# Second dense product of each layer reworked from single blocks to pairs of blocks, with a three-slot activation ring, full-bank PSUM outputs and a four-slot ring for the residual reload of x

A Trainium2 kernel in raw Bass, reviewed for correctness before it was run.

## The reference

~~~python
import numpy as np
import jax
import jax.numpy as jnp
def _softmax(x, axis=-1):
    return jax.nn.softmax(x, axis=axis)
def _gelu(x):
    return jax.nn.gelu(x, approximate=True)
def _silu(x):
    return jax.nn.silu(x)
def _sigmoid(x):
    return jax.nn.sigmoid(x)
def _layernorm(x, axis=-1, eps=1e-05):
    m = jnp.mean(x, axis=axis, keepdims=True)
    v = jnp.var(x, axis=axis, keepdims=True)
    return (x - m) / jnp.sqrt(v + eps)
def _scatter_add(tgt, idx, src, axis=0):
    return tgt.at[idx].add(src)
def _segment_sum(src, seg, n):
    return jax.ops.segment_sum(src, seg, n)
kernel_name = 'mk_gnn_preln_d1_gnn_r8_a946c1'
def setup_inputs(seed: int=0):
    np.random.seed(seed)
    _w = jnp.asarray
    def _rec_inputs():
        import jax
        import jax.numpy as jnp
        _gk = jax.random.key(seed)
        x = -0.0002117 + 1 * jax.random.normal(jax.random.fold_in(_gk, 1), (12500, 256), jnp.float32)
        _s = jax.random.randint(jax.random.fold_in(_gk, 2), (100000,), 0, 12500, jnp.int32)
        _d = jax.random.randint(jax.random.fold_in(_gk, 3), (100000,), 0, 12500, jnp.int32)
        _loop = jnp.arange(12500, dtype=jnp.int32)
        src = jnp.concatenate([_s, _d, _loop])
        dst = jnp.concatenate([_d, _s, _loop])
        _o = jnp.argsort(dst, stable=True)
        src = src[_o]
        dst = dst[_o]
        return (x, src, dst)
    x, src, dst = _rec_inputs()
    def _L0_gnn_setup():
        import jax, jax.numpy as jnp
        import numpy as np
        N = 12500
        E = 200000
        D = 256
        BN_EPS = 1e-05
        def _batchnorm(x, gamma, beta):
            mu = jnp.mean(x, axis=0)
            var = jnp.var(x, axis=0)
            return (x - mu) * jax.lax.rsqrt(var + BN_EPS) * gamma + beta
        def _gin_conv(x, src, dst, n, W1, b1, gamma, beta, W2, b2):
            agg = jax.ops.segment_sum(x[src], dst, num_segments=n)
            h = x + agg
            h = jax.nn.relu(_batchnorm(h @ W1 + b1, gamma, beta))
            return jax.nn.relu(h @ W2 + b2)
        key = jax.random.key(seed)
        ks = jax.random.split(key, 8)
        x = jax.random.normal(ks[0], (N, D), dtype=jnp.float32)
        edge_index = jax.random.randint(ks[1], (2, E), 0, N, dtype=jnp.int64)
        s = 0.02
        inp = {'x': x, 'edge_index': edge_index, 'g0': jnp.ones((D,), jnp.float32), 'b0': jnp.zeros((D,), jnp.float32), 'W1a': jax.random.normal(ks[2], (D, D), jnp.float32) * s, 'b1a': jnp.zeros((D,), jnp.float32), 'g1': jnp.ones((D,), jnp.float32), 'bt1': jnp.zeros((D,), jnp.float32), 'W1b': jax.random.normal(ks[3], (D, D), jnp.float32) * s, 'b1b': jnp.zeros((D,), jnp.float32), 'W2a': jax.random.normal(ks[4], (D, D), jnp.float32) * s, 'b2a': jnp.zeros((D,), jnp.float32), 'g2': jnp.ones((D,), jnp.float32), 'bt2': jnp.zeros((D,), jnp.float32), 'W2b': jax.random.normal(ks[5], (D, D), jnp.float32) * s, 'b2b': jnp.zeros((D,), jnp.float32)}
        return inp
    _L0_gnn_all = _L0_gnn_setup()
    _L0_gnn_in = {k: v for k, v in _L0_gnn_all.items() if k in ('g0', 'b0', 'W1a', 'b1a', 'g1', 'bt1', 'W1b', 'b1b', 'W2a', 'b2a', 'g2', 'bt2', 'W2b', 'b2b')}
    del _L0_gnn_all
    return {'x': x, 'src': src, 'dst': dst, 'L0_gnn_g0': _L0_gnn_in['g0'], 'L0_gnn_b0': _L0_gnn_in['b0'], 'L0_gnn_W1a': _L0_gnn_in['W1a'], 'L0_gnn_b1a': _L0_gnn_in['b1a'], 'L0_gnn_g1': _L0_gnn_in['g1'], 'L0_gnn_bt1': _L0_gnn_in['bt1'], 'L0_gnn_W1b': _L0_gnn_in['W1b'], 'L0_gnn_b1b': _L0_gnn_in['b1b'], 'L0_gnn_W2a': _L0_gnn_in['W2a'], 'L0_gnn_b2a': _L0_gnn_in['b2a'], 'L0_gnn_g2': _L0_gnn_in['g2'], 'L0_gnn_bt2': _L0_gnn_in['bt2'], 'L0_gnn_W2b': _L0_gnn_in['W2b'], 'L0_gnn_b2b': _L0_gnn_in['b2b']}
def reference(x, src, dst, L0_gnn_g0, L0_gnn_b0, L0_gnn_W1a, L0_gnn_b1a, L0_gnn_g1, L0_gnn_bt1, L0_gnn_W1b, L0_gnn_b1b, L0_gnn_W2a, L0_gnn_b2a, L0_gnn_g2, L0_gnn_bt2, L0_gnn_W2b, L0_gnn_b2b):
    import jax
    import jax.numpy as jnp
    def _L0_gnn_ref(x, edge_index, g0, b0, W1a, b1a, g1, bt1, W1b, b1b, W2a, b2a, g2, bt2, W2b, b2b):
        import jax, jax.numpy as jnp
        import numpy as np
        N = 12500
        E = 200000
        D = 256
        BN_EPS = 1e-05
        def _batchnorm(x, gamma, beta):
            mu = jnp.mean(x, axis=0)
            var = jnp.var(x, axis=0)
            return (x - mu) * jax.lax.rsqrt(var + BN_EPS) * gamma + beta
        def _gin_conv(x, src, dst, n, W1, b1, gamma, beta, W2, b2):
            agg = jax.ops.segment_sum(x[src], dst, num_segments=n)
            h = x + agg
            h = jax.nn.relu(_batchnorm(h @ W1 + b1, gamma, beta))
            return jax.nn.relu(h @ W2 + b2)
        n = x.shape[0]
        src, dst = (edge_index[0], edge_index[1])
        h = _batchnorm(x, g0, b0)
        h = _gin_conv(h, src, dst, n, W1a, b1a, g1, bt1, W1b, b1b)
        h = jax.nn.relu(h)
        h = _gin_conv(h, src, dst, n, W2a, b2a, g2, bt2, W2b, b2b)
        return jax.nn.relu(h)
    edge_index = jnp.stack([src, dst])
    h = jnp.maximum(_layernorm(x, axis=-1), 0.0)
    x = x + _L0_gnn_ref(h, edge_index, L0_gnn_g0, L0_gnn_b0, L0_gnn_W1a, L0_gnn_b1a, L0_gnn_g1, L0_gnn_bt1, L0_gnn_W1b, L0_gnn_b1b, L0_gnn_W2a, L0_gnn_b2a, L0_gnn_g2, L0_gnn_bt2, L0_gnn_W2b, L0_gnn_b2b)
    return x
_drawn_inputs = setup_inputs
def setup_inputs(seed=0):
    import zlib
    import numpy as np
    out = dict(_drawn_inputs(seed))
    spreads = {'L0_gnn_g0': (1.0, 0.2),
     'L0_gnn_b0': (0.0, 0.636),
     'L0_gnn_b1a': (0.0, 2.0),
     'L0_gnn_g1': (1.0, 0.536),
     'L0_gnn_bt1': (0.0, 0.516),
     'L0_gnn_b1b': (0.0, 0.1),
     'L0_gnn_b2a': (0.0, 2.0),
     'L0_gnn_g2': (1.0, 0.2),
     'L0_gnn_bt2': (0.0, 0.532),
     'L0_gnn_b2b': (0.0, 0.1)}
    factors = {}
    for name, (base, spread) in spreads.items():
        noise = np.random.default_rng([zlib.crc32(name.encode()), seed]).standard_normal(out[name].shape)
        drawn = base * np.exp(spread * noise) if base else spread * noise
        out[name] = jnp.asarray(drawn.astype(out[name].dtype))
    for name, factor in factors.items():
        out[name] = (out[name] * factor).astype(out[name].dtype)
    return out
~~~

## The kernel before

This version passed the check below.

Parts that the change does not touch are left out, as marked.

~~~python
import math
from contextlib import ExitStack
import concourse.bass as bass
from concourse import mybir
P = 128
N = 12500
D = 256
E = 212500
KC = D // P
LN_EPS = 1e-5
BN_EPS = 1e-5
NB = (N + P - 1) // P
NPAD = NB * P
LAST = N - (NB - 1) * P
CH = 7
NCH = NB // CH
LB = NCH // 2
NPAIR = NB // 2
PB = 4
DP = 260
PITCH = NB + 2
NPOS = P * PITCH
STRIDES = (4, 5)
TABLE = (1 + len(STRIDES)) * NPOS + 8
LR = 1932
NR = (E + LR - 1) // LR
TAIL = E - (NR - 1) * LR
SORT = 2048
GIVEN = 16 * P
RAW = GIVEN // P
ROWS_OF = [4, 4, 3, 2, 2, 2, 1, 1, 1]
T = len(ROWS_OF)
NT = T * NR
PAIRED = {0: (2, 3), 1: (2, 3), 2: (1, 2), 4: (0, 1), 5: (0, 1), 3: (1,)}
CODED = list(PAIRED)
HOT_AT = {0: 0, 1: 2, 2: 4, 4: 6, 5: 8, 3: 10}
FIRST_AT = {0: 11, 1: 12, 2: 13, 3: 14, 6: 15, 7: 16, 8: 17}
UNITS = 18
PRODUCTS = [([(0, FIRST_AT[t])] if t in FIRST_AT else []) + [(d, HOT_AT[t] + i) for i, d in enumerate(PAIRED.get(t, ()))]
            for t in range(T)]
LAST_PAIRED = max(CODED) + 1
SINGLE = 7
PAIR = 5
SLOT_OVER = [(2 * P, -2.0 ** (32 * 6 - 127)), (3 * P, -2.0 ** (32 * 3 - 127)), (LAST_PAIRED * P, 2.0 ** (32 * 6 - 127))]
SLOT_UNDER = [(2 * P - 1, -2.0 ** (32 * 3 - 127)), (4 * P - 1, 0.0)]
UP = 512
PAD_SRC = 1000 * P + P - 1
SRC_CAP = 13500
REMOVED = float(2 ** 22)
DROPPED = float(2 ** 126)
WHOLE = 1.5 * 2 ** 23
LN_VAR_AT = (12, 47)
LN_REST_AT = (20, 50)
NODES_PER_ROW = LR * N / E
NODE_TOL = 60
LEAST = [g * NODES_PER_ROW - NODE_TOL for g in range(NR)]
BLOCK_END = [max(g for g in range(NR) if LEAST[g] < P * (b + 1)) for b in range(NB)]
BLOCKS_AFTER = [[b for b in range(NB) if BLOCK_END[b] == g] for g in range(NR)]
BLOCKS_REACHED = [min(NB, int(LEAST[g] + 2 * NODE_TOL) // P + 2) for g in range(NR)]
RING = 38
TILE_AT, TILE_BEFORE = [], []
def place_tiles():
    at, holder = 0, [None] * RING
    for k in range(2 * NT):
        n = ROWS_OF[k % T]
        if at + n > RING:
            at = 0
        TILE_AT.append(at)
        TILE_BEFORE.append(max([h for h in holder[at:at + n] if h is not None], default=None))
        holder[at:at + n] = [k] * n
        at += n
place_tiles()
LANDINGS = 24
BN_EARLY = max(b for b in range(NB) if BLOCK_END[b - 1] + 4 <= NR - 4)
LAST_PIECES = [(0, 3), (3, 5), (5, 6), (6, 7)]
AT_ONCE = 4
TAKES = NR * RAW // AT_ONCE
QUARTER = 64
assert NB % (2 * CH) == 0 and TAIL < LR and NR < P and RAW % AT_ONCE == 0
assert all(max(b for b in TILE_BEFORE[:k + 1] if b is not None) >= k - LANDINGS for k in range(LANDINGS, 2 * NT))
assert BLOCK_END[0] >= 1 and len(BLOCKS_AFTER[NR - 1]) == 2 and max(len(x) for x in BLOCKS_AFTER[:NR - 1]) == 1
assert NB * (QUARTER + 1) <= RING * DP and 4 * SORT <= RING * DP and 2 * CH * D <= RING * DP
F32 = mybir.dt.float32
I32 = mybir.dt.int32
I16 = mybir.dt.int16
ALU = mybir.AluOpType
ACT = mybir.ActivationFunctionType
def build(nc, x, src, dst, g0, b0, W1a, b1a, g1, bt1, W1b, b1b, W2a, b2a, g2, bt2, W2b, b2b, out):
    tables = [nc.dram_tensor(f"node_rows_{i}", (TABLE, DP), F32, kind="Internal").ap() for i in range(2)]
    layers = [(W1a, b1a, g1, bt1, W1b, b1b), (W2a, b2a, g2, bt2, W2b, b2b)]
    ctx = ExitStack()
    with ctx:
        def sb(name, shape, dt=F32):
            return ctx.enter_context(nc.sbuf_tensor(name, shape, dt))
        def pb(name, shape):
            return ctx.enter_context(nc.psum_tensor(name, shape, F32))
        def sem(name):
            return ctx.enter_context(nc.semaphore(name))
        acc = sb("acc", [P, (NB + 1) * DP])
        rows = sb("rows", [P, RING * DP])
        dst_rows = rows[:, 0:GIVEN]
        src_rows = rows[:, GIVEN:2 * GIVEN]
        node_steps = rows[:, 2 * GIVEN:2 * GIVEN + LR]
        src_above = rows[:, 3 * GIVEN:3 * GIVEN + LR]
        temps = [rows[:, i * SORT:(i + 1) * SORT] for i in range(4)]
        temp_ints = [rows[:, :].bitcast(I32)[:, i * SORT:(i + 1) * SORT] for i in range(4)]
        gen_sums = rows[:, 0:NB * (QUARTER + 1)].rearrange("p (b f) -> p b f", f=QUARTER + 1)
        work = sb("work", [P, 3 * SORT])
        work_ints = work[:, :].bitcast(I32)
        keys, other, third = [work[:, i * SORT:(i + 1) * SORT] for i in range(3)]
        key_ints, other_ints, third_ints = [work_ints[:, i * SORT:(i + 1) * SORT] for i in range(3)]
        dst_int = third_ints[:, 0:GIVEN]
        src_int = other_ints[:, 0:GIVEN]
        hots = [work[:, i * UNITS * P:(i + 1) * UNITS * P] for i in range(2)]
        act_major = work[:, 0:CH * D].rearrange("p (u k f) -> p u k f", k=KC, f=P)
        pre_relu = work[:, CH * D:(CH + 2) * D].rearrange("p (u f) -> p u f", f=D)
        gen_diag = work[:, 0:AT_ONCE * P]
        gen_hot = work[:, AT_ONCE * P:2 * AT_ONCE * P]
        gen_rows = work[:, 2 * AT_ONCE * P:2 * AT_ONCE * P + AT_ONCE * (QUARTER + 1)].rearrange(
            "p (j f) -> p j f", f=QUARTER + 1)
        gen_cols = work[:, 3 * AT_ONCE * P:3 * AT_ONCE * P + 2 * AT_ONCE]
        src_all = sb("src_all", [P, NT], I32)
        lane_all = sb("lane_all", [P, NT])
        code_all = sb("code_all", [P, NR * len(CODED)])
        src_raw = sb("src_raw", [P, NR * RAW], I16)
        dst_raw = sb("dst_raw", [P, NR * RAW], I16)
        sum_major = sb("sum_major", [P, 2, KC, P])
        iota_row = sb("iota_row", [P, 3 * P])
        part_col = sb("part_col", [P, 1])
        part_place = sb("part_place", [P, 1])
        ident = sb("ident", [P, P])
# ... lines 132 to 225 left out
        transposed = sem("transposed")
        pair_measured = sem("pair_measured")
        sum_transposed = sem("sum_transposed")
        sum_taken = sem("sum_taken")
        z_done = sem("z_done")
        z_kept = sem("z_kept")
        z_measured = sem("z_measured")
        bn_step = sem("bn_step")
        bn_early = sem("bn_early")
        bn_inverted = sem("bn_inverted")
        bn_fold = sem("bn_fold")
        act_ready = sem("act_ready")
        y_done = sem("y_done")
        y_biased = sem("y_biased")
        y_out = sem("y_out")
        x_again = [sem(f"x_again{i}") for i in range(2)]
        out_stored = sem("out_stored")
        def block_of(b):
            return acc[:, bass.ds(b * DP, D)]
        def half_block(b, k):
            return acc[:, bass.ds(b * DP + k * P, P)]
        def chunk_of(c):
            return acc[:, c * (CH * DP):(c + 1) * (CH * DP)].rearrange("p (k f) -> p k f", f=DP)[:, :, 0:D]
        def dram_chunk(dram, c):
            return dram[c * (CH * P):(c + 1) * (CH * P), :].rearrange("(k p) f -> p k f", p=P)
        def short_chunk(dram, sbuf):
            first = (NCH - 1) * CH * P
            cut = first + (CH - 1) * P
            return ((dram[first:cut, :].rearrange("(k p) f -> p k f", p=P), sbuf[:, 0:CH - 1, :]),
                    (dram[cut:N, :], sbuf[0:LAST, CH - 1, :]))
        def x_slot(i):
            return rows[:, i * CH * D:(i + 1) * CH * D].rearrange("p (k f) -> p k f", f=D)
        def at(table, i):
            return table[0:1, bass.ds(i, 1)]
        def tile_rows(k, first, width):
            at_row = (TILE_AT[k] + first) * DP
            return rows[:, at_row:at_row + width]
        def landed(k):
            return 16 * (k // LANDINGS + 1)
        def last_landed(layer, i):
            return landed(max(k for k in range((layer + 1) * NT) if k % LANDINGS == i))
        def by_tile(of, tiles):
            return of[:, :].rearrange("p (g j) -> p j g", j=tiles)
        def bank_tiles(bank):
            return bank[:, :].rearrange("p (j g) -> p j g", g=P)[:, :, 0:NR]
        def places(table, b0, b1):
            return table[0:NPOS, :].rearrange("(p b) f -> p b f", b=PITCH)[:, b0:b1, :]
        def block_rows(b0, b1, step=1):
            return acc[:, :].rearrange("p (b f) -> p b f", f=DP)[:, b0:b1:step, :]
        def strided_places(table, b0, b1):
            for i, stride in enumerate(STRIDES):
# ... lines 277 to 289 left out
        EDGE_PIECES = ((0, 64), (64, NR - 1 - 64), (NR - 1, 1))
        EDGE_DMAS = 2 * len(EDGE_PIECES)
        CONST_DMAS = 6 + 8
        SPARE = sum(1 for _ in spare_places(tables[0]))
        COPY_DMAS = [sum(1 for c in range(NCH) for _ in strided_places(tables[0], c * CH, (c + 1) * CH)),
                     sum(1 for c in range(NCH - 1) for _ in strided_places(tables[0], c * CH, (c + 1) * CH))
                     + sum(1 for a, e in LAST_PIECES for _ in strided_places(tables[0], (NCH - 1) * CH + a, (NCH - 1) * CH + e))]
        TABLE_DMAS = [16 * (NCH + COPY_DMAS[0] + 2 * SPARE), 16 * (2 * NCH - 1 + len(LAST_PIECES) + sum(COPY_DMAS) + 2 * SPARE)]
        BN = 4
        POOL_LOADED = 5
        POOL_SETUP = 8
        SETUP_PLACES = 8
        SETUP_LANES = 23
        SRC_LIST = [(agg_ps[0], 0, 0, 4), (agg_ps[1], 0, 4, 8), (tr_ps[0], 0, 8, T)]
        LANE_LIST = [(tr_ps[0], 1, 8, T), (tr_ps[1], 0, 0, 4), (mm_ps[0], 0, 4, 8)]
        CODE_PLACES = [(set_ps, 0), (set_ps, 1), (set_ps, 2), (set_ps, 3), (mm_ps[1], 0), (mm_ps[1], 1)]
# ... lines 306 to 309 left out
        def _(sp):
            for c in range(2):
                sp.dma_start(chunk_of(c), dram_chunk(x, c)).then_inc(x_loaded[c], 16)
            sp.wait_ge(pool_consts, 1)
            for of, to, width in ((dst, dst_int, LR + 1), (src, src_int, LR)):
                for g, n in EDGE_PIECES:
# ... lines 316 to 318 left out
            for c in range(2, LB):
                sp.dma_start(chunk_of(c), dram_chunk(x, c)).then_inc(x_loaded[c], 16)
            for c in range(LB - 1):
                sp.wait_ge(x_loaded[c], 16)
                sp.dma_start(chunk_of(LB + c), dram_chunk(x, LB + c)).then_inc(x_loaded[c], 16)
            sp.wait_ge(x_loaded[LB - 1], 16)
            for dram, sbuf in short_chunk(x, chunk_of(NCH - 1)):
                sp.dma_start(sbuf, dram).then_inc(x_loaded[LB - 1], 16)
            sp.wait_ge(pool_consts, 2)
            for table in tables:
                for to, of in spare_places(table):
                    sp.dma_start(to, of).then_inc(table_stored, 16)
            def store_rows(t, c, done, count):
                sp.wait_ge(done, count)
                b0, b1 = c * CH, (c + 1) * CH
                sp.dma_start(places(tables[t], b0, b1), block_rows(b0, b1)).then_inc(table_stored, 16)
                for to, of in strided_places(tables[t], b0, b1):
                    sp.dma_start(to, of).then_inc(table_stored, 16)
            def store_last_rows():
                for at_block, end in LAST_PIECES:
                    b0, b1 = (NCH - 1) * CH + at_block, (NCH - 1) * CH + end
                    sp.wait_ge(y_out, b1)
                    sp.dma_start(places(tables[1], b0, b1), block_rows(b0, b1)).then_inc(table_stored, 16)
                    for to, of in strided_places(tables[1], b0, b1):
                        sp.dma_start(to, of).then_inc(table_stored, 16)
            def store_last(dram, sbuf, stored, first):
                for at_block, end in LAST_PIECES:
                    sp.wait_ge(y_out, first + (NCH - 1) * CH + end)
                    rows_of = dram[((NCH - 1) * CH + at_block) * P:min(dram.shape[0], ((NCH - 1) * CH + end) * P), :]
                    if rows_of.shape[0] % P:
                        to, of = rows_of, sbuf[0:LAST, at_block, :]
                    else:
                        to, of = rows_of.rearrange("(k p) f -> p k f", p=P), sbuf[:, at_block:end, :]
                    sp.dma_start(to, of).then_inc(stored, 16)
            for c in range(NCH):
                store_rows(0, c, h_ready, c + 1)
            for i, (wa, _, _, _, wb, bb) in enumerate(layers):
                sp.dma_start(w_a[i][:, :, :], wa.rearrange("(k p) f -> p k f", p=P)).then_inc(consts_loaded, 16)
                sp.dma_start(w_b[i][:, :, :], wb.rearrange("(k p) f -> p k f", p=P)).then_inc(consts_loaded, 16)
                sp.dma_start(bias_b[i][:, :], bb.partition_broadcast(P)).then_inc(consts_loaded, 16)
            for i, v in enumerate((g0, b0, b1a, g1, bt1, b2a, g2, bt2)):
                sp.dma_start(vec[:, i, :], v.rearrange("(k p) -> p k", p=P),
                             allow_slow_non_contiguous=True).then_inc(consts_loaded, 16)
            for c in range(NCH - 1):
                store_rows(1, c, y_out, (c + 1) * CH)
            store_last_rows()
            sp.wait_ge(walks_done, 2)
            def load_again(c):
                sp.dma_start(x_slot(c % 2), dram_chunk(x, c)).then_inc(x_again[c % 2], 16)
            load_again(0)
            load_again(1)
            for c in range(NCH - 1):
                sp.wait_ge(y_out, NB + (c + 1) * CH)
                sp.dma_start(dram_chunk(out, c), chunk_of(c)).then_inc(out_stored, 16)
                if c < NCH - 3:
                    load_again(c + 2)
                if c == NCH - 3:
                    for dram, sbuf in short_chunk(x, x_slot(1)):
                        sp.dma_start(sbuf, dram).then_inc(x_again[1], 16)
            store_last(out, chunk_of(NCH - 1), out_stored, NB)
            sp.wait_ge(out_stored, 16 * (NCH - 1 + len(LAST_PIECES)))
        @block.gpsimd
        def _(pool):
            pool.memset(dst_int, N)
            pool.memset(src_int, PAD_SRC)
            pool.memset(block_of(NB), 0.0)
            pool.memset(block_of(NB - 1), 0.0).then_inc(pool_consts, 1)
            pool.iota(iota_row[:, :], [[1, 3 * P]], base=0, channel_multiplier=0, allow_small_or_imprecise_dtypes=True)
            pool.iota(part_col[:, :], [[1, 1]], base=0, channel_multiplier=1, allow_small_or_imprecise_dtypes=True)
            pool.iota(block_start[:, :], [[P, NB]], base=0, channel_multiplier=0, allow_small_or_imprecise_dtypes=True)
            pool.memset(checks[:, :], 0.0)
            pool.memset(slot_checks[:, :], 0.0)
            pool.memset(ones[:, :], 1.0)
            pool.memset(acc[:, :].rearrange("p (b f) -> p b f", f=DP)[:, :, D:DP], 1.0).then_inc(pool_consts, 1)
            done = 0
            def setup(ins):
# ... lines 395 to 403 left out
            setup(pool.tensor_copy(src_rows, src_int))
            assert done == POOL_LOADED
            pool.wait_ge(pool_setup, done)
            setup(pool.tensor_tensor(node_steps, dst_rows[:, 0:LR], dst_rows[:, 1:LR + 1], ALU.subtract))
            setup(pool.tensor_tensor(src_above, src_rows[:, 0:LR], dst_rows[:, 0:LR], ALU.subtract))
            pool.wait_ge(pool_setup, done)
            setup(pool.tensor_tensor(keys[:, 0:LR], node_steps, node_steps, ALU.mult))
            assert done == POOL_SETUP
            pool.wait_ge(walk_ready, 1)
            freed = 0
            for layer in range(2):
                pool.wait_ge(table_stored, TABLE_DMAS[layer])
                for g in range(NR):
                    for t in range(T):
                        k = layer * NT + g * T + t
                        before = TILE_BEFORE[k]
                        if before is not None and before + 1 > freed:
                            freed = before + 1
                            pool.wait_ge(tiles_done, freed)
                        pool.indirect_dma_start(
                            tile_rows(k, 0, ROWS_OF[t] * DP), None, tables[layer][:, :],
                            bass.IndirectOffsetOnAxis(src_all[:, g * T + t:g * T + t + 1], 0)
                        ).then_inc(tile_landed[k % LANDINGS], 16)
            for i in range(LANDINGS):
                pool.wait_ge(tile_landed[i], last_landed(1, i))
        @block.tensor
        def _(pe):
            pe.sem_inc(y_done, CH)
            pe.sem_inc(sum_transposed, 2)
            pe.wait_ge(setup_done, SETUP_PLACES)
            for of, banks in ((src_rows, raw_ps[0:4]), (dst_rows, raw_ps[4:8])):
                for j in range(RAW):
                    mm = pe.transpose(banks[j // 4][:, (j % 4) * P:(j % 4 + 1) * P], of[:, j * P:(j + 1) * P], ident[:, :])
            mm.then_inc(raw_transposed, 1)
            pe.wait_ge(raw_taken, 1)
            pe.wait_ge(setup_done, SETUP_LANES)
            pe.matmul(agg_ps[0][:, 0:P], ones[:, :], lanes_diag[:, :], start=True, stop=True)
            pe.matmul(agg_ps[0][0:1, P:2 * P], first_block[:, 0:1], ident[:, :], start=True, stop=True
                      ).then_inc(setup_products, 1)
            for b in range(NB):
                pe.wait_ge(h_ready, b // CH + 1)
                for k, bank in enumerate((set_ps, agg_ps[1])):
                    mm = pe.matmul(bank[:, 0:1], half_block(b, k), ones[:, 0:1], start=(b == 0), stop=(b == NB - 1))
            mm.then_inc(bn_summed, 1)
            for q in range(NPAIR):
                if q >= PB:
                    pe.wait_ge(pair_measured, q - PB + 1)
                for u in range(2):
                    for k in range(KC):
                        at_col = (k * 2 + u) * P
                        mm = pe.transpose(pair_ps[q % PB][:, at_col:at_col + P], half_block(2 * q + u, k), ident[:, :])
                mm.then_inc(transposed, 1)
            pe.wait_ge(checks_ready, 1)
            pe.matmul(lane_ps[:, 3 * P:3 * P + 12], ones[:, :], checks[:, :], start=True, stop=True).then_inc(setup_products, 1)
            pe.wait_ge(words_ready, 1)
            pe.wait_ge(pair_measured, NPAIR)
            for of, banks in ((temps[0], SRC_LIST), (temps[1], LANE_LIST)):
                for bank, place, first, end in banks:
# ... lines 462 to 464 left out
            for t, (bank, place) in zip(CODED, CODE_PLACES):
                mm = pe.transpose(bank[:, place * P:(place + 1) * P], temps[2][:, t * P:(t + 1) * P], ident[:, :])
            mm.then_inc(lists_transposed, 1)
            def shift_product():
                pe.wait_ge(consts_loaded, 16 * CONST_DMAS)
                pe.wait_ge(bn_step, BN)
                for k in range(KC):
                    mm = pe.matmul(set_ps[0:1, 0:D], bn_shift[:, k:k + 1], w_a[0][:, k, :], start=(k == 0), stop=(k == KC - 1))
                mm.then_inc(setup_products, 1)
            def walk(layer):
                width = D + 1 if layer == 0 else D
                def sum_row(g, beside=()):
                    pe.wait_ge(onehot_ready, layer * NR + g + 1)
                    hot = hots[g % 2]
                    for t in range(T):
# ... lines 480 to 483 left out
                        for n, (row, unit) in enumerate(PRODUCTS[t]):
                            mm = pe.matmul(agg_ps[g % 2][:, 0:width], hot[:, unit * P:(unit + 1) * P],
                                           tile_rows(k, row, width),
                                           start=(t == 0 and n == 0), stop=(t == T - 1))
                        mm.then_inc(tiles_done, 1)
                def transpose_sum(b, par):
                    pe.wait_ge(sum_taken, b + (layer * NB + 1))
                    for k in range(KC):
                        mm = pe.transpose(tr_ps[par][:, k * P:(k + 1) * P], half_block(b, k), ident[:, :])
                    if layer == 0:
                        mm = pe.matmul(tr_ps[par][0:1, D:D + P], acc[:, b * DP + D:b * DP + D + 1], ident[:, :],
                                       start=True, stop=True)
                    mm.then_inc(sum_transposed, 1)
                def first_product(b, par):
                    pe.wait_ge(sum_taken, b + (layer * NB + 3))
                    pe.wait_ge(z_kept, b + (layer * NB + 1))
                    if layer == 0:
                        pe.wait_ge(setup_done, SETUP_LANES + 1)
                    for o in range(KC):
# ... lines 503 to 507 left out
                        if layer == 0:
                            mm = pe.matmul(to, shift_row[0:1, o * P:(o + 1) * P], degree_row[0:1, par, :], start=False,
                                           stop=last, skip_group_check=True)
                    mm.then_inc(z_done, 1)
                def sum_complete(b):
                    pe.wait_ge(sums_added, 2 * (layer * NR + BLOCK_END[b] + 1))
# ... lines 514 to 537 left out
                with pe.If(pe.value_load(is_general[0:1, 0:1], min_val=0, max_val=1) == 1):
                    pe.sem_inc(tiles_done, NT - 1)
                    if layer == 0:
                        shift_product()
                    pe.wait_ge(self_added, (layer + 1) * NB)
                    for q in range(D // QUARTER):
                        wide = QUARTER + (layer == 0 and q == D // QUARTER - 1)
                        first_take = (layer * (D // QUARTER) + q) * TAKES
                        with pe.Fori(0, TAKES) as take:
                            pe.wait_ge(gen_diag_ready, take + (first_take + 1))
                            pe.matmul(set_ps[:, 0:AT_ONCE * P], ones[:, :], gen_diag, start=True, stop=True
                                      ).then_inc(gen_spread, 1)
                            with pe.Fori(0, NB) as i:
                                pe.wait_ge(gen_hot_ready, take * (2 * NB) + i + (first_take * 2 * NB + 1))
                                for j in range(AT_ONCE):
                                    mm = pe.matmul(agg_ps[0][:, j * (QUARTER + 1):j * (QUARTER + 1) + wide],
                                                   gen_hot[:, j * P:(j + 1) * P], acc[:, bass.ds(i * DP + q * QUARTER, wide)],
                                                   start=True, stop=True)
                                mm.then_inc(gen_done, 1)
                            pe.wait_ge(gen_added, take * (2 * NB) + (first_take * 2 * NB + NB))
                            pe.sem_inc(gen_turns, 1)
                            with pe.Fori(0, NB) as i:
                                pe.wait_ge(gen_hot_ready, take * (2 * NB) + i + (first_take * 2 * NB + NB + 1))
                                for j in range(AT_ONCE):
                                    mm = pe.matmul(agg_ps[0][:, 0:wide], gen_hot[:, j * P:(j + 1) * P], gen_rows[:, j, 0:wide],
                                                   start=(j == 0), stop=(j == AT_ONCE - 1))
                                mm.then_inc(gen_done, 1)
                    pe.wait_ge(gen_summed, (layer + 1) * (D // QUARTER))
                    pe.sem_inc(tiles_done, 1)
                    for b in range(NB):
                        transpose_sum(b, b % 2)
                        first_product(b, b % 2)
            def second_product(layer):
                for b in range(NB):
                    m = layer * NB + b
                    pe.wait_ge(act_ready, m + 1)
                    pe.wait_ge(y_biased, m + 1)
                    for k in range(KC):
                        mm = pe.matmul(mm_ps[b % 2][:, 0:D], act_major[:, b % CH, k, :], w_b[layer][:, k, :],
                                       start=(k == 0), stop=(k == KC - 1))
                    mm.then_inc(y_done, 1)
            pe.wait_ge(walk_ready, 1)
            for layer in range(2):
                walk(layer)
                second_product(layer)
        @block.scalar
        def _(act):
            act.sem_inc(z_kept, 2)
            act.sem_inc(sum_taken, 2)
            def ln_sums(i, k):
                act.wait_ge(x_loaded[k], i * (32 if k == LB - 1 else 16) + 16)
                act.wait_ge(ln_squared, i * LB + max(k - 1, 0))
                first = (i * LB + k) * CH
                for b in range(first, first + CH):
                    ins = act.activation(unread[b % CH], block_of(b), ACT.Copy, accum_out=ln_sum[:, b:b + 1])
                ins.then_inc(ln_summed, 1)
                act.wait_ge(ln_summed, i * LB + k + 1)
                act.activation(ln_less[:, first:first + CH], ln_sum[:, first:first + CH], ACT.Copy, scale=-1.0 / D
                               ).then_inc(ln_centred, 1)
            def ln_squares(i, k):
# ... lines 598 to 600 left out
                for b in range(first, first + CH):
                    ins = act.activation(unread[b % CH], block_of(b), ACT.Square, bias=ln_less[:, b:b + 1],
                                         accum_out=ln_square[:, b:b + 1])
                ins.then_inc(ln_squared, 1)
# ... lines 605 to 608 left out
            def normalize(i):
                act.wait_ge(ln_ready, i + 1)
                for k in range(LB):
                    for u in range(CH):
                        b = (i * LB + k) * CH + u
                        ins = act.activation(block_of(b), block_of(b), ACT.Relu,
                                             bias=ln_bias[:, b:b + 1], scale=ln_scale[:, b:b + 1])
                    ins.then_inc(h_ready, 1)
# ... lines 617 to 643 left out
            act.wait_ge(bn_centred, 1)
            for q in range(NPAIR):
                act.wait_ge(transposed, q + 1)
                if q == 0:
                    act.wait_ge(ln_squared, 2 * LB)
                if q >= 3:
                    act.wait_ge(pair_measured, q - 2)
                width = 2 * P if q < NPAIR - 1 else P + LAST
                for k in range(KC):
                    ins = act.activation(unread[2 * (q % 3) + k][:, 0:width], pair_ps[q % PB][:, k * 2 * P:k * 2 * P + width], ACT.Square,
# ... lines 654 to 659 left out
            ins.then_inc(lists_ready, 1)
            def add_self(layer):
                width = D + 1 if layer == 0 else D
                act.wait_ge(self_ready, 1)
                act.wait_ge(table_stored, TABLE_DMAS[layer])
                for b in range(NB):
                    to = acc[:, b * DP:b * DP + width]
                    act.activation(to, to, ACT.Identity, scale=self_scale[:, 0:1]).then_inc(self_added, 1)
            def dense(layer):
                add_self(layer)
                if layer == 0:
                    bn_root_of(0)
                    act.wait_ge(consts_loaded, 16 * CONST_DMAS)
                bn_root_of(layer + 1)
                act.wait_ge(bn_step, (2 + layer) * BN)
                for b in range(NB):
                    act.wait_ge(y_done, layer * NB + b + 1)
                    for k in range(KC):
                        ins = act.activation(act_major[:, b % CH, k, :], half_block(b, k), ACT.Relu,
                                             bias=bn_shift[:, k:k + 1], scale=bn_scale[:, k:k + 1])
                    ins.then_inc(act_ready, 1)
            dense(0)
            dense(1)
        @block.vector
        def _(dve):
            dve.sem_inc(y_biased, 2)
            def inverse_root(stage, r, half, var, root, before, done):
                if stage == 0:
                    dve.reciprocal(r, root).then_inc(newton_step, 1)
                if stage == 1:
                    dve.wait_ge(newton_step, before + 1)
                    dve.scalar_tensor_tensor(half, var, -0.5, r, ALU.mult, ALU.mult).then_inc(newton_step, 1)
                if stage == 2:
                    dve.wait_ge(newton_step, before + 2)
# ... lines 694 to 947 left out
            def shift_of_h():
                dve.wait_ge(consts_loaded, 16 * CONST_DMAS)
                dve.wait_ge(pair_measured, NPAIR)
                scale_and_shift(0, vec[:, 0, :], vec[:, 1, :])
                dve.wait_ge(setup_products, 3)
# ... lines 953 to 976 left out
            def walk(layer):
# ... lines 978 to 1044 left out
                with dve.If(dve.value_load(is_general[0:1, 0:1], min_val=0, max_val=1) == 1):
# ... lines 1046 to 1050 left out
                    for q in range(D // QUARTER):
                        wide = QUARTER + (layer == 0 and q == D // QUARTER - 1)
                        quarter = layer * (D // QUARTER) + q
                        if quarter:
                            dve.wait_ge(gen_summed, quarter)
                        dve.memset(rows[:, 0:NB * (QUARTER + 1)], 0.0).then_inc(gen_cols_ready, 1)
                        first_take = quarter * TAKES
                        with dve.Fori(0, TAKES) as take:
# ... lines 1059 to 1070 left out
                            with dve.Fori(0, NB) as i:
# ... lines 1072 to 1074 left out
                                dve.wait_ge(gen_done, n + 1)
                                of = agg_ps[0][:, 0:AT_ONCE * (QUARTER + 1)].rearrange("p (j f) -> p j f", f=QUARTER + 1)
                                dve.tensor_tensor(gen_rows[:, :, 0:wide], gen_rows[:, :, 0:wide], of[:, :, 0:wide], ALU.add
                                                  ).then_inc(gen_added, 1)
                                dve.wait_ge(gen_added, n + 1)
                            with dve.Fori(0, NB) as i:
                                n = take * (2 * NB) + i + (first_take * 2 * NB + NB)
                                dve.scalar_tensor_tensor(
                                    gen_hot.rearrange("p (j f) -> p j f", f=P),
                                    gen_cols[:, AT_ONCE:2 * AT_ONCE].unsqueeze(2).to_broadcast([P, AT_ONCE, P]),
                                    block_start[:, bass.ds(i, 1)],
                                    iota_row[:, 0:P].unsqueeze(1).to_broadcast([P, AT_ONCE, P]),
                                    ALU.subtract, ALU.is_equal).then_inc(gen_hot_ready, 1)
                                dve.wait_ge(gen_done, n + 1)
                                to = rows[:, bass.ds(i * (QUARTER + 1), wide)]
                                dve.tensor_tensor(to, to, agg_ps[0][:, 0:wide], ALU.add).then_inc(gen_added, 1)
                                dve.wait_ge(gen_added, n + 1)
                        to = acc[:, 0:NB * DP].rearrange("p (b f) -> p b f", f=DP)[:, :, q * QUARTER:q * QUARTER + wide]
                        dve.tensor_tensor(to, to, gen_sums[:, :, 0:wide], ALU.add).then_inc(gen_summed, 1)
                    dve.wait_ge(gen_summed, (layer + 1) * (D // QUARTER))
                    dve.sem_inc(walks_done, 1)
                    for b in range(NB):
                        take_sum(b)
                        keep_z(b)
                        if b == BN_EARLY - 1:
                            measure_kept(b, place_of(b)).then_inc(bn_early, 1)
                            sum_early()
                        elif b < NB - 1:
                            measure_kept(b, place_of(b))
                dve.wait_ge(z_kept, (layer + 1) * NB + 2)
                measure(lambda k: half_block(NB - 1, k)[:, 0:LAST], place_of(NB - 1)).then_inc(z_measured, 1)
            def dense(layer):
                dve.wait_ge(z_measured, layer + 1)
                scale_and_shift(layer + 1, vec[:, 3 + 3 * layer, :], vec[:, 4 + 3 * layer, :])
                for b in range(NB):
                    par, c, u = b % 2, b // CH, b % CH
                    if layer == 1 and u == 0:
                        dve.wait_ge(x_again[c % 2], 16 * (c // 2 + 1 + (c == NCH - 1)))
                    dve.wait_ge(y_done, layer * NB + b + 1 + CH)
                    dve.tensor_tensor(pre_relu[:, par, :], mm_ps[par][:, 0:D], bias_b[layer][:, :], ALU.add
                                      ).then_inc(y_biased, 1)
                    dve.wait_ge(y_biased, layer * NB + b + 3)
                    if layer == 0:
                        dve.tensor_scalar(block_of(b), pre_relu[:, par, :], 0.0, None, ALU.max).then_inc(y_out, 1)
                    else:
                        dve.scalar_tensor_tensor(block_of(b), pre_relu[:, par, :], 0.0, x_slot(c % 2)[:, u, :],
                                                 ALU.max, ALU.add).then_inc(y_out, 1)
            dve.wait_ge(walk_ready, 1)
            begin_walk(0)
            walk(0)
            dense(0)
            dve.wait_ge(y_out, NB)
            begin_walk(1)
            walk(1)
            dense(1)
_INS = ["x", "src", "dst"] + [f"L0_gnn_{n}" for n in
                              ("g0", "b0", "W1a", "b1a", "g1", "bt1", "W1b", "b1b", "W2a", "b2a", "g2", "bt2", "W2b", "b2b")]
def kernel(**inputs):
    import numpy as np
    import concourse.bacc as bacc
    from concourse.bass_utils import run_bass_kernel_spmd
    nc = bacc.Bacc("TRN2", target_bir_lowering=False, num_devices=1)
    arrays, aps = {}, []
    for name in _INS:
        a = np.ascontiguousarray(inputs[name])
        arrays[f"in_{name}"] = a
        aps.append(nc.dram_tensor(f"in_{name}", a.shape, mybir.dt.from_np(a.dtype), kind="ExternalInput").ap())
    out = nc.dram_tensor("out_0", (N, D), F32, kind="ExternalOutput").ap()
# ... lines 1143 to 1146 left out
~~~

## The change

The dense stage after each walk handled the 98 node blocks one at a time, paying a fixed cost per instruction on ScalarE, TensorE and VectorE. This version handles 49 pairs. One activation covers two blocks per feature half, the two products fill one PSUM bank, and one bias add and one ReLU (or ReLU plus residual) serve both blocks. The activation buffer becomes a ring of three pair slots, and x is reloaded through four chunk slots so that a pair crossing a chunk boundary still reads one contiguous range and loads run further ahead.

~~~diff
--- before.py
+++ after.py
@@ -71,16 +71,18 @@
         at += n
 place_tiles()
 LANDINGS = 24
 BN_EARLY = max(b for b in range(NB) if BLOCK_END[b - 1] + 4 <= NR - 4)
+ACT_SLOTS = 3
+X_SLOTS = 4
 LAST_PIECES = [(0, 3), (3, 5), (5, 6), (6, 7)]
 AT_ONCE = 4
 TAKES = NR * RAW // AT_ONCE
 QUARTER = 64
 assert NB % (2 * CH) == 0 and TAIL < LR and NR < P and RAW % AT_ONCE == 0
 assert all(max(b for b in TILE_BEFORE[:k + 1] if b is not None) >= k - LANDINGS for k in range(LANDINGS, 2 * NT))
 assert BLOCK_END[0] >= 1 and len(BLOCKS_AFTER[NR - 1]) == 2 and max(len(x) for x in BLOCKS_AFTER[:NR - 1]) == 1
-assert NB * (QUARTER + 1) <= RING * DP and 4 * SORT <= RING * DP and 2 * CH * D <= RING * DP
+assert NB * (QUARTER + 1) <= RING * DP and 4 * SORT <= RING * DP and X_SLOTS * CH * D <= RING * DP
 F32 = mybir.dt.float32
 I32 = mybir.dt.int32
 I16 = mybir.dt.int16
 ALU = mybir.AluOpType
@@ -111,10 +113,10 @@
         key_ints, other_ints, third_ints = [work_ints[:, i * SORT:(i + 1) * SORT] for i in range(3)]
         dst_int = third_ints[:, 0:GIVEN]
         src_int = other_ints[:, 0:GIVEN]
         hots = [work[:, i * UNITS * P:(i + 1) * UNITS * P] for i in range(2)]
-        act_major = work[:, 0:CH * D].rearrange("p (u k f) -> p u k f", k=KC, f=P)
-        pre_relu = work[:, CH * D:(CH + 2) * D].rearrange("p (u f) -> p u f", f=D)
+        act_major = work[:, 0:2 * ACT_SLOTS * D].rearrange("p (s k u f) -> p s k u f", k=KC, u=2, f=P)
+        pre_relu = work[:, 2 * ACT_SLOTS * D:(2 * ACT_SLOTS + 4) * D].rearrange("p (s u f) -> p s u f", u=2, f=D)
         gen_diag = work[:, 0:AT_ONCE * P]
         gen_hot = work[:, AT_ONCE * P:2 * AT_ONCE * P]
         gen_rows = work[:, 2 * AT_ONCE * P:2 * AT_ONCE * P + AT_ONCE * (QUARTER + 1)].rearrange(
             "p (j f) -> p j f", f=QUARTER + 1)
@@ -237,9 +239,9 @@
         act_ready = sem("act_ready")
         y_done = sem("y_done")
         y_biased = sem("y_biased")
         y_out = sem("y_out")
-        x_again = [sem(f"x_again{i}") for i in range(2)]
+        x_again = [sem(f"x_again{i}") for i in range(X_SLOTS)]
         out_stored = sem("out_stored")
         def block_of(b):
             return acc[:, bass.ds(b * DP, D)]
         def half_block(b, k):
@@ -363,19 +365,19 @@
                 store_rows(1, c, y_out, (c + 1) * CH)
             store_last_rows()
             sp.wait_ge(walks_done, 2)
             def load_again(c):
-                sp.dma_start(x_slot(c % 2), dram_chunk(x, c)).then_inc(x_again[c % 2], 16)
-            load_again(0)
-            load_again(1)
+                sp.dma_start(x_slot(c % X_SLOTS), dram_chunk(x, c)).then_inc(x_again[c % X_SLOTS], 16)
+            for c in range(X_SLOTS):
+                load_again(c)
             for c in range(NCH - 1):
                 sp.wait_ge(y_out, NB + (c + 1) * CH)
                 sp.dma_start(dram_chunk(out, c), chunk_of(c)).then_inc(out_stored, 16)
-                if c < NCH - 3:
-                    load_again(c + 2)
-                if c == NCH - 3:
-                    for dram, sbuf in short_chunk(x, x_slot(1)):
-                        sp.dma_start(sbuf, dram).then_inc(x_again[1], 16)
+                if c + X_SLOTS < NCH - 1:
+                    load_again(c + X_SLOTS)
+                if c + X_SLOTS == NCH - 1:
+                    for dram, sbuf in short_chunk(x, x_slot((NCH - 1) % X_SLOTS)):
+                        sp.dma_start(sbuf, dram).then_inc(x_again[(NCH - 1) % X_SLOTS], 16)
             store_last(out, chunk_of(NCH - 1), out_stored, NB)
             sp.wait_ge(out_stored, 16 * (NCH - 1 + len(LAST_PIECES)))
         @block.gpsimd
         def _(pool):
@@ -427,9 +429,9 @@
             for i in range(LANDINGS):
                 pool.wait_ge(tile_landed[i], last_landed(1, i))
         @block.tensor
         def _(pe):
-            pe.sem_inc(y_done, CH)
+            pe.sem_inc(y_done, ACT_SLOTS)
             pe.sem_inc(sum_transposed, 2)
             pe.wait_ge(setup_done, SETUP_PLACES)
             for of, banks in ((src_rows, raw_ps[0:4]), (dst_rows, raw_ps[4:8])):
                 for j in range(RAW):
@@ -567,15 +569,16 @@
                     for b in range(NB):
                         transpose_sum(b, b % 2)
                         first_product(b, b % 2)
             def second_product(layer):
-                for b in range(NB):
-                    m = layer * NB + b
+                for q in range(NPAIR):
+                    m = layer * NPAIR + q
                     pe.wait_ge(act_ready, m + 1)
                     pe.wait_ge(y_biased, m + 1)
-                    for k in range(KC):
-                        mm = pe.matmul(mm_ps[b % 2][:, 0:D], act_major[:, b % CH, k, :], w_b[layer][:, k, :],
-                                       start=(k == 0), stop=(k == KC - 1))
+                    for u in range(2):
+                        for k in range(KC):
+                            mm = pe.matmul(mm_ps[q % 2][:, u * D:(u + 1) * D], act_major[:, m % ACT_SLOTS, k, u, :],
+                                           w_b[layer][:, k, :], start=(k == 0), stop=(k == KC - 1))
                     mm.then_inc(y_done, 1)
             pe.wait_ge(walk_ready, 1)
             for layer in range(2):
                 walk(layer)
@@ -671,12 +674,14 @@
                     bn_root_of(0)
                     act.wait_ge(consts_loaded, 16 * CONST_DMAS)
                 bn_root_of(layer + 1)
                 act.wait_ge(bn_step, (2 + layer) * BN)
-                for b in range(NB):
-                    act.wait_ge(y_done, layer * NB + b + 1)
+                for q in range(NPAIR):
+                    m = layer * NPAIR + q
+                    act.wait_ge(y_done, m + 1)
                     for k in range(KC):
-                        ins = act.activation(act_major[:, b % CH, k, :], half_block(b, k), ACT.Relu,
+                        ins = act.activation(act_major[:, m % ACT_SLOTS, k, :, :],
+                                             block_rows(2 * q, 2 * q + 2)[:, :, k * P:(k + 1) * P], ACT.Relu,
                                              bias=bn_shift[:, k:k + 1], scale=bn_scale[:, k:k + 1])
                     ins.then_inc(act_ready, 1)
             dense(0)
             dense(1)
@@ -1105,21 +1110,27 @@
                 measure(lambda k: half_block(NB - 1, k)[:, 0:LAST], place_of(NB - 1)).then_inc(z_measured, 1)
             def dense(layer):
                 dve.wait_ge(z_measured, layer + 1)
                 scale_and_shift(layer + 1, vec[:, 3 + 3 * layer, :], vec[:, 4 + 3 * layer, :])
-                for b in range(NB):
-                    par, c, u = b % 2, b // CH, b % CH
-                    if layer == 1 and u == 0:
-                        dve.wait_ge(x_again[c % 2], 16 * (c // 2 + 1 + (c == NCH - 1)))
-                    dve.wait_ge(y_done, layer * NB + b + 1 + CH)
-                    dve.tensor_tensor(pre_relu[:, par, :], mm_ps[par][:, 0:D], bias_b[layer][:, :], ALU.add
+                for q in range(NPAIR):
+                    m, par, b = layer * NPAIR + q, q % 2, 2 * q
+                    dve.wait_ge(y_done, m + 1 + ACT_SLOTS)
+                    dve.tensor_tensor(pre_relu[:, par, :, :], mm_ps[par][:, 0:2 * D].rearrange("p (u f) -> p u f", f=D),
+                                      bias_b[layer][:, :].unsqueeze(1).to_broadcast([P, 2, D]), ALU.add
                                       ).then_inc(y_biased, 1)
-                    dve.wait_ge(y_biased, layer * NB + b + 3)
+                    if layer == 1:
+                        for c in range(NCH):
+                            if b <= c * CH < b + 2:
+                                dve.wait_ge(x_again[c % X_SLOTS], 16 * (c // X_SLOTS + 1 + (c == NCH - 1)))
+                    dve.wait_ge(y_biased, m + 3)
                     if layer == 0:
-                        dve.tensor_scalar(block_of(b), pre_relu[:, par, :], 0.0, None, ALU.max).then_inc(y_out, 1)
+                        dve.tensor_scalar(block_rows(b, b + 2)[:, :, 0:D], pre_relu[:, par, :, :], 0.0, None, ALU.max
+                                          ).then_inc(y_out, 2)
                     else:
-                        dve.scalar_tensor_tensor(block_of(b), pre_relu[:, par, :], 0.0, x_slot(c % 2)[:, u, :],
-                                                 ALU.max, ALU.add).then_inc(y_out, 1)
+                        at_x = b % (X_SLOTS * CH)
+                        dve.scalar_tensor_tensor(block_rows(b, b + 2)[:, :, 0:D], pre_relu[:, par, :, :], 0.0,
+                                                 rows[:, at_x * D:(at_x + 2) * D].rearrange("p (u f) -> p u f", f=D),
+                                                 ALU.max, ALU.add).then_inc(y_out, 2)
             dve.wait_ge(walk_ready, 1)
             begin_walk(0)
             walk(0)
             dense(0)
~~~

## The check

The check is the build for the chip, then a run in the instruction-level simulator with its race detector on. The run must end, and the outputs must be finite and agree with the reference within bounds. The ways it can end:

A. it passes
B. a data race: two accesses to the same memory (SBUF, PSUM or DRAM) that nothing orders, a PSUM bank conflict among them
C. a semaphore race: a wait that different increments can meet, or an increment or clear that is not ordered with a wait and can change what the wait sees
D. deadlock or hang: instructions wait on each other for ever, whether the build finds the cycle, the simulator stops, or the run times out
E. NaN or inf turns up in an output or on the way
F. wrong values: finite, but they differ from the reference by more than the check allows
G. a read of memory that was never written or still holds another tile's data, or an access out of bounds
H. the build refuses the kernel: no space, an operand or instruction that the hardware rules do not allow, or a check of the builder such as low-precision accumulation
I. the chip stops the program with an error

## The review, before the run

The numbers used below are NB = 98, NPAIR = 49, CH = 7, NCH = 14, D = 256, DP = 260 and RING·DP = 9880.

**y_done and the act_major ring.** PE seeds 3 and adds one per pair.
- ScalarE waits `y_done, m + 1`, so pair m-3 has been multiplied before slot `m % 3` is rewritten.
- VectorE waits `m + 1 + ACT_SLOTS`, which is exactly product m. After layer 0 the count is 52, and layer 1's first pair (m = 49) waits for 53, so old counts cannot satisfy it.
- PE waits `act_ready, m + 1`, with one increment per pair from the k = 1 activation.

**mm_ps banks and y_biased.** The seed is 2, and PE's wait for m+1 means pair m-2 has left the bank.
- NPAIR is odd, so pairs 48 and 49 both use bank 0, and at that seam the wait covers only pair 47. The second walk lies between them. VectorE passes `wait_ge(y_out, NB)` before `begin_walk(1)`, and PE waits on `onehot_ready`, so the read of pair 48 is ordered first.
- `pre_relu` has the same parity seam, closed by the same wait.
- Earlier first-product results in these banks are gone before ScalarE can raise `act_ready`, through `z_kept`, `z_measured` and `bn_step`.

**PSUM rules.** The output is 2·256 fp32, exactly one 2 KiB bank. The setup code already uses `mm_ps[0]` at four tiles wide. The u = 0 group stops before u = 1 starts. The PSUM page of the Trainium skill says a first matmul clears the bank's status bits and leaves the data, so the finished u = 0 columns survive. The setup products in `agg_ps[0]` rely on the same thing.

**Overlap in work.** `act_major` is 0:1536 and `pre_relu` is 1536:2560. The second half of parity 1 now enters `hots[1]`, which starts at 2304; the old layout stopped there.
- VectorE writes it only after a `y_done` from PE work that follows the walk's matmuls.
- The next hots are built only after `y_out` reaches 98, when every ReLU has finished reading. The last `y_done` wait (52) also covers all PE reads of `act_major`.

**Residual ring.** Four slots take 7168 of 9880 columns.
- Block b sits at index (b//7 % 4)·7 + b%7 = b % 28. Since b and 28 are even, a pair never wraps.
- Chunk c's semaphore is waited on in the pair holding block 7c: pair 6 waits for chunk 1 and pair 90 for chunk 13.
- The counts are 16·(c//4+1). Slot 1 gets chunks 1, 5, 9 and two DMAs for 13, which makes 80, matching the extra term.
- A reload of slot `c % 4` follows `y_out >= 98 + 7(c+1)`, so a straddling pair such as (6, 7) has been read. Chunk 13 is loaded after c = 9.
- Partitions 84 to 127 of block 97 hold chunk 9's old x, finite and never stored.

**y_out.** It rises by 2. A wait of 7 is met at 8, with blocks 0 to 7 written. The tail waits of 94, 96, 97 and 98 (plus 98 in layer 1) are reachable. VectorE is the only incrementer.

**acc reuse.** VectorE overwrites blocks 2q and 2q+1 after product q, which follows ScalarE's read of the same pair. Columns 256 to 259 are not touched.

**Shapes and numerics.** ScalarE reads [P,2,128] and writes [P,2,128]. PE takes `act_major[:, s, k, u, :]` for block 2q+u. The bias broadcast uses the `unsqueeze(1).to_broadcast` form already present. Summation order per element is unchanged.

**Least trust.** The first doubtful place is `then_inc(y_out, 2)` on a VectorE instruction. The skill's overview says compute semaphores step by 1. The shown code uses larger steps only in `sem_inc` and on DMAs, so a builder check could object. The second is the non-general increment of `walks_done`, which is left out. It must cover the whole ring now that x reaches column 7168, though the name and the general branch suggest that it marks the end of the walk.

A 86%, B 4%, C 1%, D 2%, E 0.5%, F 2%, G 1%, H 3%, I 0.5%.

Forecast: A

## The result

The version passed the check. It also gave the right result on a Trainium2 chip.

## Which parts matter

Each of these was run through the same check:

- the change without its part at lines 241 to 369 (from `x_again = [sem(f"x_again{i}") for i in range(2)]`) of the kernel before: was refused by the build ("IndexError: list index out of range /   line 1154, in kernel: build(nc, *aps, out) /   line 688, in build: @block.vector")
- the change without its part at lines 431 to 577 (from `pe.sem_inc(y_done, CH)`) of the kernel before: was refused by the build ("AssertionError: matmul output partition dimension mismatch: expected 256 (lhsT free dimension), but got 128 /   line 1153, in kernel: build(nc, *aps, out) /   line 431, in build: @block.tensor")
- the change without its part at lines 675 to 1121 (from `for b in range(NB):`) of the kernel before: was refused by the build ("AssertionError: activation free size mismatch: AP[0] has 256 elements per partition, AP[1] has 128 elements per partition /   line 1146, in kernel: build(nc, *aps, out) /   line 586, in build: @block.scalar")

## Why

The version passed the simulator check with the race detector on and was right on a Trainium2 chip. The three runs with a part left out were all refused by the build, so they show how the parts depend on each other in shape and index. They test no count and no ordering. Apart from those three runs, no slip described below was run.

**Activation ring.** PE seeds `pe.sem_inc(y_done, ACT_SLOTS)`. ScalarE's `act.wait_ge(y_done, m + 1)` therefore means product m-3 is done before slot `m % ACT_SLOTS` is rewritten. VectorE's `dve.wait_ge(y_done, m + 1 + ACT_SLOTS)` means product m is done. With the old seed of 7 beside the new waits, ScalarE could pass after product m-7 and VectorE after product m-4, a race on `act_major` and on the bank.

**One bank for two products.** PE runs u outside and k inside, so the u = 0 group is complete before u = 1 starts. The PSUM page of the Trainium skill says a first matmul clears the written bits of the whole bank in its quadrants and keeps the data. With the loops swapped, the u = 1 start would fall between the two k steps of u = 0, and the second step would overwrite instead of add. The values would be wrong, and the chip would raise no error.

**The seam between layers.** NPAIR is 49, so pairs 48 and 49 (counted as m) both use bank 0 and half 0 of `pre_relu`. The wait `pe.wait_ge(y_biased, m + 1)` covers only pair 47 there. `dve.wait_ge(y_out, NB)` before `begin_walk(1)`, and PE's waits on `onehot_ready` in the second walk, supply the missing order.

**Residual ring.** The index `b % (X_SLOTS * CH)` is b mod 28, and b is even, so a pair never wraps. Three slots would give mod 21, and the pair at block 20 would read past the ring instead of block 21's slot. The test `b <= c * CH < b + 2` also catches chunks that start at an odd block, such as block 7. A test on even block starts alone would miss them. For chunk 13 the wait is 80: chunks 1, 5 and 9 give 48 and its two DMAs give 32. Without the `(c == NCH - 1)` term the wait would be 64, which can pass with one DMA unfinished.

**y_out in steps of two.** SP's waits use `wait_ge`, so an odd target such as 7 is met at 8, when blocks 0 to 7 are written. The build, the simulator and the chip all accepted `then_inc(y_out, 2)` on VectorE instructions.

**What the left-out parts show.**
- Without the reload part, `x_again` has two entries while VectorE indexes it modulo 4, hence "IndexError: list index out of range".
- Without the PE part, the old `act_major[:, b % CH, k, :]` selects 2 × 128 columns in the new layout, hence "expected 256 (lhsT free dimension), but got 128".
- Without the ScalarE and VectorE part, the same old index meets a 128-column input: "AP[0] has 256 elements per partition, AP[1] has 128 elements per partition".

**Not settled.** The reload now reaches column 7168 of `rows`, and `sp.wait_ge(walks_done, 2)` must cover all of that. The pass supports this for the branch the check's data took. No run shows which value `is_general` had, so the other branch stays unproved. No timing is shown, so any gain in speed is open too.

## On a chip

The version was also right on a Trainium2 chip, so the pair layout, the full-bank output and the step of two on `y_out` held there. What stays open is other data, in particular the other `is_general` branch, and orderings that one chip run need not expose. This rests on the reported chip result and the printed code; nothing shown gives the number of runs.

## The review in hindsight

The forecast of A was right. The deciding step was counting each semaphore from its seed over both layers and noticing that 49 is odd: "pairs 48 and 49 both use bank 0, and at that seam the wait covers only pair 47". It then found the order in `wait_ge(y_out, NB)` and `onehot_ready` rather than assuming that the parity waits sufficed.

The doubt over `then_inc(y_out, 2)` was fair against the skill's overview, which gives compute increments as 1. The result shows that the build, simulator and chip accept 2 here. The doubt over `walks_done` is answered by the pass only for the branch that ran.

One real flaw is in naming. "pair 6 waits for chunk 1 and pair 90 for chunk 13" uses block numbers, while elsewhere the review numbers pairs by m or q, or names both blocks. Blocks 6 and 7 are q = 3, and blocks 90 and 91 are q = 45. The reasoning is unaffected.

The PSUM line is correct: "The u = 0 group stops before u = 1 starts" is the order on which the safety depends, and it comes from u being the outer loop.

## What to carry to other kernels

When work is regrouped from single blocks to pairs, recount every semaphore from its seed, and check the seam between passes when the new trip count is odd. If two accumulation groups share a PSUM bank and quadrants and each begins with its own `start=True` matmul, finish one before the other starts, because a first matmul clears the written bits of the whole bank in its quadrants. For a ring read in pairs, check that the ring length is even and that every chunk start, odd ones included, meets a wait. A layout shared by several engines has to change in all of them; here the build caught each half-made change by shape or index, but those refusals say nothing about ordering.
